# A change to a kernel

A Trainium2 kernel in raw Bass. Each change is traced through the code before it is run; then its result is given, and at the end why.

## The inputs

The reference program's inputs, by name, type and shape:

~~~text
L0_attn_u: float32 [4, 1024, 256]
L0_attn_Wq: float32 [256, 256]
L0_attn_bq: float32 [256]
L0_attn_Wk: float32 [256, 256]
L0_attn_bk: float32 [256]
L0_attn_Wv: float32 [256, 256]
L0_attn_bv: float32 [256]
L0_attn_ssm_k_kernel: float32 [256, 512]
L0_attn_ssm_k_D: float32 [256]
L0_attn_ssm_kernel: float32 [32, 512]
L0_attn_D: float32 [32]
L0_attn_Wo: float32 [256, 256]
L0_attn_bo: float32 [256]
L0_ffn_Wr: float32 [256, 8]
L0_ffn_W1: float32 [8, 256, 1024]
L0_ffn_W2: float32 [8, 1024, 256]
L0_c: float32 [4, 256]
L0_wmod: float32 [256, 1536]
~~~

## The kernel

This version passes the check below. Parts that the changes do not touch are left out, as marked.

~~~python
from contextlib import ExitStack, contextmanager
import numpy as np
import concourse.bass as bass
from concourse import mybir
ALU = mybir.AluOpType
ACT = mybir.ActivationFunctionType
AX = mybir.AxisListType
F32 = mybir.dt.float32
I32 = mybir.dt.int32
U32 = mybir.dt.uint32
F32R = mybir.dt.float32r
P = 128
B, L, D = 4, 1024, 256
TB = L // P
TILES = B * TB
DC = D // P
# ... lines 17 to 31 left out
E, F, TOPK = 8, 1024, 2
TOKENS = B * L
CAP = -(-TOKENS * TOPK * 5 // (4 * E))
SLOTS = E * CAP
FC = F // P
BLOCKS = CAP // P
NB = (4, 3, 3)
GROUPS = len(NB)
# ... lines 40 to 42 left out
PAIRS = (E - 2) // 2
WIDE = 3 * D + E
ROW = 2 * D + E
OUT_ROWS = TOKENS + CAP
LISTS = E * BLOCKS
# ... lines 48 to 58 left out
BITS = 30
LOGIT_BANK = (2, 2, 0, 1)
# ... lines 61 to 65 left out
def constants():
# ... lines 67 to 73 left out
    token = (np.arange(B)[None, None, :] * L + np.arange(TB)[None, :, None] * P + p[:, None, None]).reshape(P, TILES)
# ... lines 75 to 77 left out
    return {
# ... lines 79 to 83 left out
        "group_before": (same & (p[:, None] < p[None, :])).astype(np.float32),
        "digit_int": np.tile(np.append(4 ** np.arange(BITS // 2 - 1, -1, -1)[:, None] * np.arange(1, 4), [0, 0, 0]).astype(np.int32), (P, 1)),
        "expert_id": np.tile(np.arange(E, dtype=np.float32), (P, 1)),
        "slot_base": ((p // 16) * CAP).astype(np.float32)[:, None],
# ... lines 88 to 92 left out
    def link(self, instruction):
        self.n += 1
        instruction.then_inc(self.sem, 1)
        self.eng.wait_ge(self.sem, self.base + self.n)
# ... lines 97 to 104 left out
def adaln_block(nc, u, w_qkv, b_all, k_taps, kD, ssm, sD, w_out, Wr, W1, W2, cT, wmod, K, out):
    with ExitStack() as ctx:
        def sb(name, shape, dt=F32):
            return ctx.enter_context(nc.sbuf_tensor(name, shape, dt))
        def sem(name):
            return ctx.enter_context(nc.semaphore(name))
        qkv = sb("qkv", [P, TILES, WIDE])
        qkv_at = nc.sbuf_base - 4 * TILES * WIDE
        arena = sb("arena", [P, ARENA])
        arena_at = nc.sbuf_base - 4 * ARENA
        qkv_r = nc.alloc_sbuf_tensor_at("qkv_rounded", [P, TILES, WIDE], F32R, offset=qkv_at)
        arena_r = nc.alloc_sbuf_tensor_at("arena_rounded", [P, ARENA], F32R, offset=arena_at)
        ps = ctx.enter_context(nc.psum_tensor("ps", [P, 8, BANK], F32))
# ... lines 118 to 120 left out
        def parts_at(name, starts, shape):
            return [nc.alloc_sbuf_tensor_at(f"{name}_{part}", shape, F32R, offset=arena_at + 4 * start)
# ... lines 123 to 154 left out
        kv_buf = [region(R1 + 2048 * i, 2048).rearrange("p (t j i) -> p t j i", t=TILES, i=NJ) for i in range(2)]
        kv_parts = [parts(f"kv{i}", FT + 4096 * i, [P, 2048]) for i in range(2)]
        toep_raw = [region(start, TOEP) for start in (KK0 + 3328, MA0 + 2 * TOEP)]
        toep_parts = [parts(f"toep{i}", start, [P, TOEP]) for i, start in enumerate((KK0, MA0))]
        qy = [region(T0 + 512 * g, 512).rearrange("p (t j i) -> p t j i", t=2 * B, i=NJ) for g in range(4)]
        mod_d = region(R2, 4096).rearrange("p (b m d) -> p b m d", b=B, m=4)
        x_again = [region(FT + 2048 * i, 2048).rearrange("p (t d) -> p t d", t=TB) for i in range(2)]
        yT = region(IT, 2048).rearrange("p (c t) -> p c t", c=DC)
        h2T = [region(start, 2048).rearrange("p (c t) -> p c t", c=DC) for start in (R1, R1 + 2048, IT + 2048, IT)]
        wo_gated = region(KK0, 4 * DC * D).rearrange("p (b c n) -> p b c n", b=B, c=DC)
# ... lines 165 to 171 stand in the diff
        is_gt = region(T0 + 256, 256)
        is_eq = region(T0 + 512, 256)
        scan = region(T0 + 768, 256)
        rank = region(T0 + 1024, 256)
        keep = region(T0 + 1280, 256)
        ones_l = region(T0 + 1536, 256)
        junk = [region(T0 + start, 256) for start in (1792, 3072, 3328)]
        picked = region(T0 + 2048, 256).rearrange("p (t e) -> p t e", t=TILES)
        top_i = region(T0 + 2304, 256).bitcast(U32).rearrange("p (t e) -> p t e", t=TILES)
        gate_cols = region(T0 + 2816, 256).rearrange("p (r e b q) -> p r e b q", r=2, e=E, b=B)
        row_max, row_sum = (region(T0 + 2560 + TILES * i, TILES) for i in range(2))
        chosen = region(T0 + 2048, 512).rearrange("p (r t e) -> p r t e", r=2, t=TILES)
# ... lines 184 to 186 left out
        table = region(T0 + 3584, P + 2 * LISTS + TILES)
        lane, block_id, code, trash = (table[:, lo:hi] for lo, hi in (
            (0, P), (P, P + LISTS), (P + LISTS, P + LISTS + TILES), (P + LISTS + TILES, P + 2 * LISTS + TILES)))
# ... lines 190 to 192 left out
        code_0 = arena_r[:, KK0:KK0 + TILES * BLOCKS].rearrange("p (t n) -> p t n", n=BLOCKS)
        code_of = [arena_r[:, start:start + TILES * REST].rearrange("p (t n) -> p t n", n=REST)
                   for start in (KK0 + TILES * BLOCKS, IT)]
# ... lines 196 to 203 left out
        gate_rows, x_rows, prob_rows = (qkv[:, 16:16 + BLOCKS, lo:hi] for lo, hi in ((D, 2 * D), (2 * D, 3 * D), (3 * D, WIDE)))
        turned_marks = [region(R2 + 768 + 1024 * i, P) for i in range(2)]
        ident = sb("ident_sb", [P, P])
        group_ones = sb("group_ones_sb", [P, P])
        group_before = sb("group_before_sb", [P, P])
        sign = sb("sign_sb", [P, 2])
        eps = sb("eps", [P, 1])
        unread = sb("unread", [P, 1])
        c_sb = sb("c_sb", [P, DC, B])
        c_exp = sb("c_exp", [P, DC, B])
        siluT = sb("siluT", [P, DC, B])
        modT = sb("modT", [P, 4, DC, B])
        stats = sb("stats", [P, TB, 6])
        mean_var = sb("mean_var", [P, TB, 2])
        std = sb("std", [P, TB])
        shift = sb("shift", [P, TB])
        wr_sb = sb("wr_sb", [P, DC, E])
        sD_sb = sb("sD_sb", [HEADS, 1])
        digit_int = sb("digit_int_sb", [P, 3 * BITS // 2 + 3], I32)
        reached = sb("reached", [P, 3])
        expert_id = sb("expert_id_sb", [P, E])
        slot_base = sb("slot_base_sb", [P, 1])
        theta = sb("theta", [P, 1], I32)
        base = sb("base", [P, 3], I32)
        cand = sb("cand", [P, 3], I32)
# ... lines 229 to 236 stand in the diff
        chain_v, chain_g = sem("vector_chain"), sem("gpsimd_chain")
        idle_set, x_half_in, var_half, std_half, shift_half, h_half, wmod_late_in = (
            sem(n) for n in ("idle_set", "x_half_in", "var_half", "std_half", "shift_half", "h_half", "wmod_late_in"))
        consts_in, c_in, w_qkv_in, kk_in, kD_in, ssm_in, wmod_in, bias_in, dft_in, idft_in = (
            sem(n) for n in ("consts_in", "c_in", "w_qkv_in", "kk_in", "kD_in", "ssm_in", "wmod_in",
                             "bias_in", "dft_in", "idft_in"))
        eps_set, exp_c, siluT_ready, modT_psum, modT_ready, mod_psum, mod_read, mod_ready, mod_out = (
            sem(n) for n in ("eps_set", "exp_c", "siluT_ready", "modT_psum", "modT_ready", "mod_psum", "mod_read",
# ... lines 245 to 268 left out
        shift_ready, norm2_ready, h2_psum, h2_ready, h2T_psum, h2T_ready, logit_psum, logit_ready = (
            sem(n) for n in ("shift_ready", "norm2_ready", "h2_psum", "h2_ready", "h2T_psum", "h2T_ready",
                             "logit_psum", "logit_ready"))
        ones_ready = sem("ones_ready")
        centred, exp_done, gate_ready, gateT_psum, count_ready, count_psum, slots_ready, slotT_psum = (
            sem(n) for n in ("centred", "exp_done", "gate_ready", "gateT_psum", "count_ready",
                             "count_psum", "slots_ready", "slotT_psum"))
# ... lines 276 to 289 left out
        def rows_of(b, lo, hi):
            return tile_view[:, :, bass.ds(b, 1), lo:hi].rearrange("p t o n -> p t (o n)")
        def mod_of(table, b, m, shape):
            return table[:, bass.ds(b, 1), m, :].to_broadcast(shape)
# ... lines 294 to 311 left out
        def join_parities(dst, src):
            even, odd = (parity_tiles(src, o) for o in range(2))
            nc.vector.tensor_tensor(dst[:, 0:JR // 2], even, odd, ALU.add)
            return nc.vector.tensor_tensor(dst[:, JR // 2:JR], even, odd, ALU.subtract)
# ... lines 316 to 321 left out
        def turned_half(link):
            nc.vector.scalar_tensor_tensor(s_re[:, :, 1], s_im[:, :, 0], sign[:, 1:2], s_re[:, :, 1], ALU.mult, ALU.add)
            link(nc.vector.scalar_tensor_tensor(s_im[:, :, 1], s_re[:, :, 0], sign[:, 0:1], s_im[:, :, 1], ALU.mult, ALU.add))
        def taps_of(unit):
            return (part[:, :, columns(unit)].unsqueeze(2).to_broadcast([P, JR, 2, COLS]) for part in (kk_real, kk_imag))
        def real_products(link, unit):
            k_re, k_im = taps_of(unit)
            nc.vector.tensor_tensor(t0, k_re, s_re, ALU.mult)
            link(nc.vector.tensor_tensor(t1, k_im, s_im, ALU.mult))
        def real_difference(link):
            link(nc.vector.tensor_tensor(t0, t0, t1, ALU.subtract))
        def imaginary_products(link, unit):
            k_re, k_im = taps_of(unit)
            nc.vector.tensor_tensor(t1, k_re, s_im, ALU.mult)
            link(nc.vector.tensor_tensor(s_re, k_im, s_re, ALU.mult))
        def imaginary_sum(link):
            link(nc.vector.tensor_tensor(s_im, t1, s_re, ALU.add))
        def folded_product(dve, link, unit):
            if unit >= 3:
                dve.wait_ge(conv_psum, CT * (unit - 2))
            for parity, op in enumerate((ALU.add, ALU.subtract)):
# ... lines 343 to 359 left out
        def _(sp):
# ... lines 361 to 368 left out
            sp.dma_start(bias, b_all.to_broadcast([P, 4 * D])).then_inc(bias_in, 16)
# ... lines 370 to 375 left out
            for dst, name in ((sign, "sign"), (group_ones, "group_ones"),
                              (group_before, "group_before"), (digit_int, "digit_int"),
                              (expert_id, "expert_id"),
                              (slot_base, "slot_base")):
                sp.dma_start(dst[:], K[name]).then_inc(consts_in, 16)
            sp.dma_start(wr_sb[:], Wr.rearrange("(c p) e -> p c e", p=P)).then_inc(consts_in, 16)
# ... lines 382 to 395 left out
            for unit in range(UNITS):
                e = slice(2 * D + columns(unit).start, 2 * D + columns(unit).stop)
                for parity in range(2):
                    sp.wait_ge(conv_ready, CT * unit + CT + (parity + 1) * CT // 2)
                    for half in range(2):
                        sp.dma_start(tile_view[parity::2, half::2, unit // 2, e],
                                     k_stage[half * P // 2:(half + 1) * P // 2, parity::2, columns(unit)]).then_inc(k_turned[unit % 2], 16)
# ... lines 403 to 406 left out
            for h in range(HEADS):
# ... lines 408 to 410 left out
                if h == 1:
                    sp.dma_start(woT, w_out.rearrange("(c p) n -> p c n", p=P)).then_inc(wo_in, 16)
                    for b in range(B):
                        sp.dma_start(mod_d[:, b].rearrange("p m d -> p (m d)"),
                                     mod_dram[b:b + 1, :].to_broadcast([P, 4 * D])).then_inc(mod_d_in, 16)
                if h == 3:
                    sp.wait_ge(mod_d_in, 16 * B)
                if 4 <= h < 4 + B:
                    sp.dma_start(row_tiles[h - 4, :, :, 0:D],
                                 mod_d[:, h - 4, 3:4, :].to_broadcast(ALL)).then_inc(gates_out, 16)
# ... lines 421 to 446 left out
            for e in range(2, E):
# ... lines 448 to 450 left out
        def _(pool):
# ... lines 452 to 457 left out
            nc.gpsimd.tensor_tensor(ssm_pad[0:HEADS, TOEP - 1:TOEP], ssm_pad[0:HEADS, TOEP - 1:TOEP], sD_sb[:],
                                    ALU.add).then_inc(ssm_ready, 2)
            pool.wait_ge(w_qkv_high, 1)
            nc.gpsimd.tensor_tensor(wqkv_parts[0][1][:], wqkvT[:, 0], wqkv_parts[0][0][:].bitcast(F32),
                                    ALU.subtract).then_inc(w_qkv_low, 1)
            for b in range(B):
                for g in range(4):
                    high, low = (hT_parts[b % 2][a][:, g % 2, g // 2 * BANK:(g // 2 + 1) * BANK] for a in range(2))
                    pool.wait_ge(hT_high, 4 * b + g + 1)
                    nc.gpsimd.tensor_tensor(low, h_full[g % 2], high.bitcast(F32), ALU.subtract).then_inc(hT_low, 1)
                    if b == 0 and g == 1:
                        pool.wait_ge(kk_in, 16)
                        pool.wait_ge(kD_in, 16)
                        nc.gpsimd.tensor_tensor(kkT[0:1, 0, :], kkT[0:1, 0, :], kD_row[0:1, :], ALU.add).then_inc(kkT_ready, 1)
            with pool.Fori(0, HEADS // 2) as hh:
                for s in range(2):
                    h = hh * 2 + s
                    pool.wait_ge(toep_high, h + 1)
                    nc.gpsimd.tensor_tensor(toep_parts[s][1][:], backwards(toep_raw[s]), toep_parts[s][0][:].bitcast(F32),
                                            ALU.subtract).then_inc(toep_low, 1)
                    for g in range(4):
                        pool.wait_ge(kv_high, 4 * h + g + 1)
                        quarter = slice(512 * g, 512 * g + 512)
                        nc.gpsimd.tensor_tensor(kv_parts[s][1][:, quarter], kv_flat[s][:, quarter],
                                                kv_parts[s][0][:, quarter].bitcast(F32), ALU.subtract).then_inc(kv_low, 1)
            def weights_low(e, pieces):
                q = e % 2
                for piece in pieces:
                    pool.wait_ge(w_high, PIECES * e + piece + 1)
                    nc.gpsimd.tensor_tensor(w_piece(q, 1, piece), raw_piece(q, piece), w_piece(q, 0, piece).bitcast(F32),
                                            ALU.subtract).then_inc(w_low, 1)
# ... lines 489 to 494 left out
            def add_rows(e, g):
                for j in range(FIRST_BLOCK[g], FIRST_BLOCK[g] + NB[g]):
# ... lines 497 to 501 left out
                    nc.gpsimd.indirect_dma_start(
                        out[:, :], bass.IndirectOffsetOnAxis(ap=to_row[:, column:column + 1], axis=0),
                        y_sb[column % RING], None, compute_op=ALU.add).then_inc(added[column % RING], 16)
# ... lines 505 to 511 left out
            for e in range(E):
                for g in range(GROUPS):
                    if e + 1 < E:
                        weights_low(e + 1, (PIECES_OF if e else PIECES_OF_FIRST)[g])
                    add_rows(e, g)
                    if e + 1 < E:
# ... lines 518 to 524 left out
        def _(act):
# ... lines 526 to 537 left out
            def normalize_x(b):
                act.wait_ge(var_ready, b + 1)
                first = TB // 2 if b == 0 else 0
                nc.scalar.activation(std[:, first:TB], mean_var[:, first:TB, 1], ACT.Sqrt, bias=eps[:]).then_inc(std_ready, 1)
                act.wait_ge(x_shift_ready, b + 1)
                scaled_rows(b, range(first, TB)).then_inc(h_ready, 1)
            def h_high(b, pieces=range(4)):
                for g in pieces:
                    half, dc = g // 2, g % 2
                    act.wait_ge(h_full_ready, 4 * b + g + 1)
                    copy(hT_parts[b % 2][0][:, dc, half * BANK:(half + 1) * BANK], h_full[g % 2]).then_inc(hT_high, 1)
# ... lines 549 to 561 left out
            for half in range(2):
                act.wait_ge(kk_spec_psum, half + 1)
                nc.scalar.activation(kk_parity[:, 1024 * half:1024 * half + 1024],
                                     ps[:, 2 * half:2 * half + 2].rearrange("p a n -> p (a n)"),
# ... lines 566 to 605 left out
            def normalize(b):
# ... lines 607 to 609 left out
                for half in range(2):
                    for t in range(half * TB // 2, (half + 1) * TB // 2):
                        last = nc.scalar.activation(tile_view[:, t, b, 2 * D:3 * D], tile_view[:, t, b, D:2 * D], ACT.Identity,
                                                    scale=std[:, t:t + 1], bias=shift[:, t:t + 1])
                    last.then_inc(norm2_ready, 1)
            def h2_turned(b):
                for g in range(4):
                    half, dc = g // 2, g % 2
                    act.wait_ge(h2T_psum, 4 * b + g + 1)
                    nc.scalar.activation(h2T[b][:, dc, half * BANK:(half + 1) * BANK], ps[:, 2 + g % 2], ACT.Identity,
# ... lines 620 to 626 stand in the diff
                    act.wait_ge(h2_psum, 4 * b + m + 1)
                    copy(tile_view[:, 2 * m:2 * m + 2, b, 2 * D:3 * D],
                         ps[:, 6 + m % 2].rearrange("p (t d) -> p t d", t=2)).then_inc(h2_ready, 1)
            act.wait_ge(consts_in, 16 * 7)
            copy(group_ones_r, group_ones[:]).then_inc(ones_ready, 1)
            y_turned(0)
            y_turned(1)
            normalize(0)
            for b in range(B):
# ... lines 636 to 652 left out
            for k, width in enumerate((BLOCKS, REST)):
                act.wait_ge(mark_psum, k + 1)
                copy(turned_marks[k][0:width, :], ps[0:width, 4 + k, 0:P]).then_inc(mark_copied, 1)
# ... lines 656 to 659 left out
            def groups(pair, ks):
                for k in ks:
                    e, g, n, kb, local = at(pair, k)
                    width = NB[g] * P
                    for f in range(FC):
                        act.wait_ge(hid_psum, FC * n + f + 1)
                        nc.scalar.activation(hid_parts[0][:, BANK * f:BANK * f + width], ps[:, f % 4, 0:width],
# ... lines 667 to 688 left out
        def _(dve):
            chain = Chain(dve, chain_v)
            link = chain.link
            def tt(o, a, b_, op):
                return nc.vector.tensor_tensor(o, a, b_, op)
# ... lines 694 to 700 left out
            def finish_stats(b):
                if b >= 1:
                    dve.wait_ge(h_ready, b)
                first = TB // 2 if b == 0 else 0
                for t in range(first, TB):
# ... lines 706 to 708 left out
                link(nc.vector.reciprocal(std[:, first:TB], std[:, first:TB]))
                dve.wait_ge(var_ready, b + 1)
                nc.vector.scalar_tensor_tensor(shift[:, first:TB], mean_var[:, first:TB, 0], -1.0, std[:, first:TB],
                                               ALU.mult, ALU.mult).then_inc(x_shift_ready, 1)
                dve.wait_ge(x_shift_ready, b + 1)
            def first_half_stats():
# ... lines 715 to 722 left out
                link(nc.vector.reciprocal(std[:, 0:TB // 2], std[:, 0:TB // 2]))
                dve.wait_ge(var_half, 1)
                nc.vector.scalar_tensor_tensor(shift[:, 0:TB // 2], mean_var[:, 0:TB // 2, 0], -1.0, std[:, 0:TB // 2],
                                               ALU.mult, ALU.mult).then_inc(shift_half, 1)
                dve.wait_ge(shift_half, 1)
            def h_rows(b, pieces=range(4)):
                for g in pieces:
# ... lines 730 to 733 left out
                    nc.vector.tensor_scalar(h_full[g % 2], ps[:, g], modT[:, 2, dc, b:b + 1], modT[:, 0, dc, b:b + 1],
                                            ALU.mult, ALU.add).then_inc(h_full_ready, 1)
            def clamp(m):
                v = mod_row[0:B, m * D:(m + 1) * D]
                link(nc.vector.tensor_scalar(clamp_b[0:B, :], v, -1.0, None, ALU.mult))
                nc.vector.tensor_scalar(clamp_a[0:B, :], v, 0.0, 2.0, ALU.is_ge, ALU.mult)
                link(tt(clamp_b[0:B, :], clamp_b[0:B, :], v, ALU.max))
                nc.vector.tensor_scalar_max(clamp_b[0:B, :], clamp_b[0:B, :], 0.25)
                link(nc.vector.tensor_scalar_add(clamp_a[0:B, :], clamp_a[0:B, :], -1.0))
                link(tt(v, clamp_a[0:B, :], clamp_b[0:B, :], ALU.mult))
# ... lines 744 to 752 left out
            def taps_joined():
# ... lines 754 to 756 left out
                for dst, part in ((kk_real, real), (kk_imag, imag)):
                    last = join_parities(dst.unsqueeze(2), kk_parity_view[:, part])
                link(last)
                dve.sem_inc(taps_ready, 1)
            def qkv_rows(b, t):
                dve.wait_ge(qkv_psum, TB * b + t + 1)
                bank = 4 + 2 * (t % 2)
                tt(qkv[:, t * B + b, 0:3 * D], ps[:, bank:bank + 2].rearrange("p a n -> p (a n)")[:, 0:3 * D], bias[:, 0:3 * D],
                   ALU.add).then_inc(qkv_ready, 1)
# ... lines 766 to 804 left out
            link(nc.vector.reciprocal(c_exp[:], c_exp[:]))
            tt(siluT[:], c_sb[:], c_exp[:], ALU.mult).then_inc(siluT_ready, 1)
# ... lines 807 to 817 left out
            tt(wqkv_parts[1][1][:], wqkvT[:, 1], wqkv_parts[1][0][:].bitcast(F32), ALU.subtract).then_inc(w_qkv_low, 1)
# ... lines 819 to 863 left out
            def first_products(h, b):
                k_i = tile_view[:, :, b, h * NJ + 2 * D:(h + 1) * NJ + 2 * D].unsqueeze(2).to_broadcast([P, TB, NJ, NJ])
                v_j = tile_view[:, :, b, h * NJ + D:(h + 1) * NJ + D].unsqueeze(3).to_broadcast([P, TB, NJ, NJ])
                return tt(kv_buf[h][:, b::B], k_i, v_j, ALU.mult)
            def products(h, s):
                for g in range(4):
                    tiles = slice(8 * g, 8 * g + 8)
                    k_i = qkv[:, tiles, bass.ds(h * NJ + 2 * D, NJ)].unsqueeze(2).to_broadcast([P, 8, NJ, NJ])
                    v_j = qkv[:, tiles, bass.ds(h * NJ + D, NJ)].unsqueeze(3).to_broadcast([P, 8, NJ, NJ])
                    tt(kv_buf[s][:, tiles], k_i, v_j, ALU.mult).then_inc(kv_ready, 1)
            def gate_and_sum(h, s):
                for g in range(4):
                    tiles = slice(8 * g, 8 * g + 8)
                    q_i = qkv[:, tiles, bass.ds(h * NJ, NJ)].unsqueeze(2).to_broadcast([P, 8, NJ, NJ])
                    dve.wait_ge(mix_psum, 4 * h + g + 6)
                    tt(qy[g], ps[:, 4 * s + g].rearrange("p (t j i) -> p t j i", t=8, i=NJ), q_i,
                       ALU.mult).then_inc(mix_read, 1)
                    dve.wait_ge(mix_read, 4 * h + g + 1 + 8)
                    dve.sem_inc(waited, 1)
                    nc.vector.tensor_reduce(qkv[:, tiles, bass.ds(h * NJ, NJ)],
                                            qy[g], AX.X, ALU.add).then_inc(head_summed, 1)
# ... lines 885 to 899 left out
            tt(bo_gated, bias[:, 3 * D:4 * D].unsqueeze(1).to_broadcast([P, B, D]), mod_d[:, :, 0, :], ALU.mult).then_inc(bo_ready, 1)
            gate_and_sum(HEADS - 2, 0)
            for b in range(B):
                tt(wo_gated[:, b], woT, mod_d[:, b, 0:1, :].to_broadcast([P, DC, D]), ALU.mult).then_inc(wo_ready, 1)
            gate_and_sum(HEADS - 1, 1)
            def add_bias(b):
                dve.wait_ge(bo_ready, 1)
                dve.wait_ge(x_again_in[b % 2], 16 * (b // 2 + 1))
                tt(x_again[b % 2], x_again[b % 2], bo_gated[:, b:b + 1, :].to_broadcast(ALL), ALU.add).then_inc(x_ready, 1)
            def residual(b):
# ... lines 910 to 912 left out
                tt(rows_of(b, D, 2 * D), att, x_again[b % 2], ALU.add).then_inc(x2_ready, 1)
# ... lines 914 to 919 left out
                for t in range(TB):
                    last = nc.vector.bn_aggr(mean_var[:, t, :], stats[:, t, :])
                last.then_inc(var2_ready, 1)
                dve.wait_ge(std2_ready, b + 1)
                link(nc.vector.reciprocal(std[:], std[:]))
                dve.wait_ge(var2_ready, b + 1)
                nc.vector.scalar_tensor_tensor(shift[:], mean_var[:, :, 0], -1.0, std[:], ALU.mult, ALU.mult).then_inc(shift_ready, 1)
                dve.wait_ge(shift_ready, b + 1)
# ... lines 928 to 952 stand in the diff
                for which, op in ((lower, ALU.min), (total, ALU.max)):
                    last = tt(which, index[:, :, 0], index[:, :, 1], op)
                link(last)
                for which, mask in ((lower, first), (total, second)):
                    last = tt(of_row(mask, b), ids, which.unsqueeze(2).to_broadcast(ROUTES), ALU.is_equal)
# ... lines 958 to 967 stand in the diff
            residual(0)
            residual(1)
            for b in range(B):
                if b == B - 1:
                    choose_experts(b - 1)
                if b + 2 < B:
                    add_bias(b + 2)
                centre_logits(b)
# ... lines 976 to 979 left out
            nc.vector.tensor_copy(count[:, 3:4], eps[:])
            nc.vector.memset(theta[:], 0)
            nc.vector.memset(ones_l, 1.0)
# ... lines 983 to 985 left out
            link(nc.vector.tensor_copy(gate_l, ps[:, 0, 0:256]))
            with chain.loop(BITS // 2 // ROUNDS, 4 * ROUNDS) as turn:
                for i in range(ROUNDS):
                    n = turn * ROUNDS + i
                    link(tt(cand[:], base[:], accepted[:].to_broadcast([P, 3]), ALU.bitwise_or))
                    for d in range(3):
                        last = nc.vector.tensor_scalar(junk[d], gate_l, cand[:, d:d + 1].bitcast(F32), None, ALU.is_ge, ALU.add,
                                                       accum_out=count[:, d:d + 1])
                    last.then_inc(count_ready, 1)
                    link(tt(theta[:], theta[:], accepted[:], ALU.bitwise_or))
                    tt(base[:], theta[:].to_broadcast([P, 3]), digit_int[:, bass.ds(n * 3 + 3, 3)], ALU.bitwise_or)
                    dve.wait_ge(count_psum, n + 1)
                    link(nc.vector.scalar_tensor_tensor(reached[:], ps[:, 1, 0:3], float(CAP), cand[:].bitcast(F32),
                                                        ALU.is_ge, ALU.mult))
# ... lines 1000 to 1022 stand in the diff
                src = ps[:, 2, par * P:(par + 1) * P].rearrange("p (e b q) -> p q b e", e=E, b=B)
                last = nc.vector.tensor_copy(dst, src)
            link(last)
            link(tt(chosen, slot_t.unsqueeze(1).to_broadcast([P, 2, TILES, E]), both, ALU.mult))
            link(nc.vector.tensor_reduce(slot, chosen, AX.X, ALU.add))
            link(nc.vector.tensor_scalar(slot_hi, slot, 1.0 / P, -(P + 1) / 2 / P, ALU.mult, ALU.add))
            link(nc.vector.tensor_scalar_add(slot_hi, slot_hi, MAGIC))
            link(nc.vector.tensor_scalar_add(slot_hi, slot_hi, -MAGIC))
            link(nc.vector.scalar_tensor_tensor(slot_lo, slot_hi, -float(P), slot, ALU.mult, ALU.add))
            dve.wait_ge(table_in, 16)
            def mark_codes(dst, r, lo, hi):
                shape = [P, TILES, hi - lo]
                link(tt(dst, block_id[:, lo:hi].unsqueeze(1).to_broadcast(shape), slot_hi[:, r].unsqueeze(2).to_broadcast(shape),
                        ALU.is_equal))
                tt(dst, dst.bitcast(F32), code.unsqueeze(2).to_broadcast(shape), ALU.mult).then_inc(codes_ready, 1)
            def mark_lanes(r, c):
                if r:
                    dst, shape = lane_second[:, 4 * c:4 * c + 4], [P, 4, 2, P]
                    lanes = lane.unsqueeze(1).unsqueeze(1).to_broadcast(shape)
                    slots = slot_lo[:, 1, 8 * c:8 * c + 8].rearrange("p (t o) -> p t o", o=2).unsqueeze(3).to_broadcast(shape)
                else:
                    dst, shape = lane_first[:, 8 * c:8 * c + 8], [P, 8, P]
                    lanes = lane.unsqueeze(1).to_broadcast(shape)
                    slots = slot_lo[:, 0, 8 * c:8 * c + 8].unsqueeze(2).to_broadcast(shape)
                tt(dst, lanes, slots, ALU.is_equal).then_inc(lanes_ready, 1)
            def row_numbers(v, lo, hi):
                late, none = after_half[:, lo:hi], unused[:, lo:hi]
                nc.vector.tensor_scalar(late, v, 0.0, -1.0, ALU.is_gt, ALU.mult)
                link(nc.vector.scalar_tensor_tensor(none, v, 0.0, trash[:, lo:hi], ALU.is_equal, ALU.mult))
                nc.vector.scalar_tensor_tensor(from_row[:, lo:hi], v, float(HALF_ROWS), late, ALU.add, ALU.add).then_inc(from_ready, 1)
                link(tt(none, none, late, ALU.add))
                nc.vector.scalar_tensor_tensor(to_row[:, lo:hi], v, float(HALF_ROWS), none, ALU.add, ALU.add).then_inc(to_ready, 1)
            def weights_low(pieces):
                for piece in pieces:
                    dve.wait_ge(w_high, piece + 1)
                    tt(w_piece(0, 1, piece), raw_piece(0, piece), w_piece(0, 0, piece).bitcast(F32), ALU.subtract).then_inc(w_low, 1)
# ... lines 1059 to 1070 left out
            def turned(n):
                for dc in range(DC):
                    dve.wait_ge(xeT_high, DC * n + dc + 1)
                    tt(xeT_parts[1][dc], ps[:, 6 + dc], xeT_parts[0][dc].bitcast(F32), ALU.subtract).then_inc(xeT_low, 1)
            def second_choices():
                mark_codes(code_of[1], 1, BLOCKS, LISTS)
            def rest_of_rows():
                dve.wait_ge(code_psum, 3)
                dve.wait_ge(rest_copied, 1)
                link(tt(code_rest[:, 0:REST], code_rest[:, 0:REST], ps[:, 3, 0:REST], ALU.add))
                row_numbers(code_rest[:, 0:REST], BLOCKS, LISTS)
            def groups(pair, ks):
                for k in ks:
                    e, g, n, kb, local = at(pair, k)
                    width = NB[g] * P
                    for f in range(FC):
                        dve.wait_ge(hid_high, FC * n + f + 1)
                        nc.vector.scalar_tensor_tensor(hid_parts[1][:, BANK * f:BANK * f + width], ps[:, f % 4, 0:width], 0.0,
                                                       hid_parts[0][:, BANK * f:BANK * f + width].bitcast(F32),
                                                       ALU.max, ALU.subtract).then_inc(hid_low, 1)
# ... lines 1091 to 1094 left out
                    for t in range(NB[g]):
                        i, block = (local + t) % RING, FIRST_BLOCK[g] + t
                        dve.wait_ge(ye_part, kb + t + 1)
                        nc.vector.scalar_tensor_tensor(y_sb[i], ps[:, 4 + (local + t) % 2, 0:D], prob_rows[:, block, bass.ds(e, 1)],
                                                       y_sb[i], ALU.mult, ALU.add).then_inc(ye_sum, 1)
                        dve.wait_ge(ye_sum, kb + t + 1)
                        tt(y_sb[i], y_sb[i], gate_rows[:, block], ALU.mult).then_inc(ye_ready, 1)
# ... lines 1102 to 1109 left out
        def _(pe):
            mm, transpose = nc.tensor.matmul, nc.tensor.transpose
            pe.wait_ge(idle_set, 1)
            for _ in range(5):
                mm(ps[:, 7, :], idle[:, 0:P], idle, start=True, stop=True)
            pe.wait_ge(siluT_ready, 1)
            pe.wait_ge(wmod_in, 16)
            def modulation_columns(i, w, lo):
                for dc in range(DC):
                    for c in range(DC):
                        last = mm(modT_ps[:, i, dc], w[:, c, lo + dc * P:lo + (dc + 1) * P], siluT[:, c, :],
# ... lines 1121 to 1124 left out
            def late_modulation():
# ... lines 1126 to 1129 left out
                for a in range(2):
                    for c in range(DC):
                        last = mm(ps[0:B, 1 + a, :], siluT[:, c, :], wmod_b[:, c, a * BANK:(a + 1) * BANK],
                                  start=c == 0, stop=c == DC - 1)
                    last.then_inc(mod_psum, 1)
            def taps_spectrum():
# ... lines 1136 to 1138 left out
                for j in range(JP):
                    for parity in range(2):
                        for c in range(parity, CT, 2):
                            last = mm(ps[:, j, parity * D:(parity + 1) * D], dft[:, c, j * P:(j + 1) * P], kkT[:, c, :],
# ... lines 1143 to 1145 left out
            def h_transposes(b, pieces=range(4)):
# ... lines 1147 to 1154 left out
                for g in pieces:
                    half, dc = g // 2, g % 2
                    if b >= 1:
                        pe.wait_ge(h_full_ready, 4 * (b - 1) + g + 1)
                    for t in range(4):
                        last = transpose(ps[:, g, t * P:(t + 1) * P],
                                         x_buf[b % 2][:, half * 4 + t, dc * P:(dc + 1) * P], ident[:])
                    last.then_inc(hT_psum, 1)
            def qkv_products(b, tiles):
                pe.wait_ge(hT_low, 4 * b + 2 * (tiles[0] // (TB // 2)) + 2)
                for tb in tiles:
                    bank = 4 + 2 * (tb % 2)
                    if b >= 1 or tb >= 2:
                        pe.wait_ge(qkv_ready, TB * b + tb - 1)
                    in_order = slice(tb * P, (tb + 1) * P)
                    every_other = slice(tb // 2 * 2 * P + tb % 2, tb // 2 * 2 * P + 2 * P, 2)
                    for lo, hi, times in ((0, 512, in_order), (512, 768, every_other)):
                        for dc in range(DC):
                            for i, (a, x) in enumerate(PASSES):
                                last = mm(ps[:, bank + lo // BANK, 0:hi - lo], hT_parts[b % 2][a][:, dc, times],
                                          wqkv_parts[dc][x][:, lo:hi], start=dc == 0 and i == 0, stop=dc == DC - 1 and i == 2)
# ... lines 1176 to 1179 left out
            for _ in range(FILL_FIRST):
                mm(ps[:, 7, :], idle[:, 0:P], idle, start=True, stop=True)
            pe.wait_ge(w_qkv_low, 2)
            def forward(unit):
# ... lines 1184 to 1186 left out
                for j in range(JP):
                    pe.wait_ge(spec_ready, JP * unit + j + 1)
                    for parity in range(2):
                        for c in range(parity, CT, 2):
                            e = slice(2 * D + columns(unit).start, 2 * D + columns(unit).stop)
                            halves = tile_view[:, c::CT, b, e]
                            last = mm(ps[:, j, parity * D:(parity + 1) * D].rearrange("p (h e) -> p h e", h=2),
                                      dft[:, c, j * P:(j + 1) * P], halves, start=c == parity, stop=c == CT - 2 + parity)
                    last.then_inc(spec_psum, 1)
            def inverse(unit):
                pe.wait_ge(qkv_ready, TB * B)
                for i, c in enumerate(BY_PARITY):
# ... lines 1199 to 1201 left out
                    for j in range(JP):
                        last = mm(ps[:, 4 + c, 0:D].rearrange("p (h e) -> p h e", h=2), idft[:, j, c * P:(c + 1) * P],
# ... lines 1204 to 1235 left out
            for _ in range(FILL_HEADS):
                mm(ps[:, 0, 0:P], group_ones[:], ident[:], start=True, stop=True)
            with pe.Fori(0, HEADS // 2) as hh:
                for s in range(2):
                    h = hh * 2 + s
                    pe.wait_ge(toep_low, h + 1)
                    for g in range(4):
# ... lines 1243 to 1245 left out
                        for o in range(OFFS):
                            lo = max(2 * g, o)
                            if lo <= 2 * g + 1:
                                steps.append((o, lo))
                        for n, (o, lo) in enumerate(steps):
                            cnt = (2 * g + 2 - lo) * B
                            src = slice((lo - o) * B * 64, (lo - o) * B * 64 + cnt * 64)
                            for i, (a, x) in enumerate(PASSES):
                                last = mm(ps[:, 4 * s + g, (lo - 2 * g) * B * 64:BANK],
# ... lines 1255 to 1257 left out
            def y_transposes(b):
                for g in range(4):
# ... lines 1260 to 1264 left out
                    for t in range(4):
                        tb = (g % 2) * 4 + t
                        last = transpose(ps[:, g % 2, t * P:(t + 1) * P],
                                         tile_view[:, tb, b, (g // 2) * P:(g // 2 + 1) * P], ident[:])
                    last.then_inc(yT_psum, 1)
            def attention_out(b):
                pe.wait_ge(yT_ready, 4 * b + 4)
                pe.wait_ge(wo_ready, b + 1)
                if b >= 1:
                    pe.wait_ge(x2_ready, b)
                else:
                    pe.wait_ge(mix_read, 4 * HEADS + 8)
                for tb in range(TB):
                    for cc in range(DC):
                        last = mm(ps[:, 4 + tb // 2, (tb % 2) * D:(tb % 2 + 1) * D], yT[:, cc, tb * P:(tb + 1) * P],
                                  wo_gated[:, b, cc, :], start=cc == 0, stop=cc == DC - 1)
# ... lines 1281 to 1287 stand in the diff
                        pe.wait_ge(norm2_ready, 2 * b + half + 1)
                    if g >= 2:
                        pe.wait_ge(h2T_ready, 4 * b + g - 1)
                    for t in range(4):
                        last = transpose(ps[:, 2 + g % 2, t * P:(t + 1) * P],
                                         tile_view[:, half * 4 + t, b, 2 * D + dc * P:2 * D + (dc + 1) * P], ident[:])
                    last.then_inc(h2T_psum, 1)
            def router(b):
                for tb in range(TB):
                    if tb % 4 == 0:
                        pe.wait_ge(h2T_ready, 4 * b + tb // 2 + 2)
# ... lines 1299 to 1305 stand in the diff
            for b in range(B):
                h2_transposes(b)
                if b + 2 < B:
                    y_transposes(b + 2)
                router(b)
                if b + 2 < B:
                    attention_out(b + 2)
            pe.wait_ge(gate_ready, B)
            for par in range(2):
                cols = gate_cols[:, par].rearrange("p e b q -> p (e b q)")
                last = transpose(ps[:, 0, par * P:(par + 1) * P], cols, ident[:])
            last.then_inc(gateT_psum, 1)
            def rows_back(n):
# ... lines 1319 to 1321 left out
                for t in range(2):
                    for dc in range(DC):
                        last = transpose(ps[:, 6 + m % 2, t * D + dc * P:t * D + (dc + 1) * P],
                                         h2T[b][:, dc, (2 * m + t) * P:(2 * m + t + 1) * P], ident[:])
                last.then_inc(h2_psum, 1)
            rows_back(0)
            pe.wait_ge(ones_ready, 1)
            for i in range(BITS // 2):
                pe.wait_ge(count_ready, i + 1)
# ... lines 1331 to 1340 stand in the diff
            last.then_inc(slotT_psum, 1)
            def mark_rows(bank, codes, lanes, width, by_chunk):
                for t in range(TILES):
                    if by_chunk and t % 8 == 0:
                        pe.wait_ge(lanes_ready, t // 8 + 1)
                    end = mm(ps[:, bank, 0:width], lanes(t), codes[:, t], start=t == 0, stop=t == TILES - 1)
                end.then_inc(code_psum, 1)
            def mark_rows_turned(k, bank, codes, width, by_chunk):
                for t in range(TILES):
                    if by_chunk and t % 8 == 0:
                        pe.wait_ge(lanes_ready, t // 8 + 1)
                    end = mm(ps[0:width, bank, 0:P], codes[:, t], lane_first[:, t], start=t == 0, stop=t == TILES - 1)
                end.then_inc(mark_psum, 1)
                pe.wait_ge(mark_copied, k + 1)
                transpose(ps[:, bank, 2 * P:2 * P + width], turned_marks[k][0:width, :], ident[0:width, 0:width]).then_inc(code_psum, 1)
# ... lines 1356 to 1368 left out
            def groups(pair, ks):
                for k in ks:
                    e, g, n, kb, local = at(pair, k)
                    q, width = k // GROUPS % 2, NB[g] * P
# ... lines 1373 to 1375 left out
                    for f in range(FC):
# ... lines 1377 to 1380 left out
                        for dc in range(DC):
                            for i, (a, x) in enumerate(PASSES):
                                last = mm(ps[:, f % 4, 0:width], w1_parts[q][a][:, dc * F + f * P:dc * F + (f + 1) * P],
                                          xeT_parts[x][dc][:, 0:width],
# ... lines 1385 to 1390 left out
                    for t in range(NB[g]):
                        bank = 4 + (local + t) % 2
                        if ks is not FIRST or local + t >= 2:
                            pe.wait_ge(ye_sum, kb + t - 1)
                        for f in range(FC):
# ... lines 1396 to 1398 left out
                            mm(ps[:, bank].rearrange("p (a d) -> p a d", a=2), high, w2_parts[q][:, :, f], start=f == 0, stop=False)
                            last = mm(ps[:, bank, 0:D], low, w2_parts[q][:, 0, f], start=False, stop=f == FC - 1)
# ... lines 1401 to 1444 left out
~~~

## The check

Each version is built for the chip and then run in the instruction-level simulator with its race detector on. The run must end, and the outputs must be finite and agree with the reference within bounds. A version can fail by a data race, a semaphore race, a deadlock, NaN or inf, wrong values, a read of memory that it has not written, or a refusal by the build. The simulator fills memory that was never written with NaN and refuses most reads of bytes that still belong to an earlier tile.

## Change 1, to the kernel above

~~~diff
--- before.py
+++ after.py
@@ -165,7 +165,7 @@
         bo_gated = region(T0 + 3072, B * D).rearrange("p (b n) -> p b n", b=B)
         group_ones_r = arena_r[:, KK0 + 3968:KK0 + 3968 + P]
         routing = region(MA0, 2048).rearrange("p (a t e) -> p a t e", a=8, t=TILES)
-        logits, _, top_v, top_f, first, second, routed, slot_t = (routing[:, a] for a in range(8))
+        logits, centred_l, top_v, top_f, first, second, routed, slot_t = (routing[:, a] for a in range(8))
         both = routing[:, 4:6]
         probs = qkv[:, :, 3 * D:WIDE]
         gate_l = region(T0, 256)
@@ -229,8 +229,9 @@
         accepted = sb("accepted", [P, 1], I32)
         count = sb("count", [P, 4], F32R)
         need = sb("need", [P, 1])
-        row_total = sb("row_total", [P, 1])
-        before = sb("before", [P, 1])
+        before = sb("before", [P, 2])
+        row_counts = sb("row_counts", [P, 2])
+        limit = sb("limit", [P, 1])
         mod_dram = nc.dram_tensor("mod_scratch", [B, 4 * D], F32)
         ssm_dram = nc.dram_tensor("ssm_scratch", [HEADS, PAD], F32)
         row_dram = nc.dram_tensor("row_scratch", [TOKENS, ROW], F32)
@@ -620,7 +621,7 @@
                                          scale=modT[:, 3, dc, b:b + 1], bias=modT[:, 1, dc, b:b + 1]).then_inc(h2T_ready, 1)
             def exponentials(b):
                 act.wait_ge(centred, b + 1)
-                of_row = [v.rearrange("p (t b) e -> p t b e", b=B)[:, :, b] for v in (probs, logits)]
+                of_row = [v.rearrange("p (t b) e -> p t b e", b=B)[:, :, b] for v in (probs, centred_l)]
                 nc.scalar.activation(*of_row, ACT.Exp).then_inc(exp_done, 1)
             def h2_rows(b):
                 for m in range(4):
@@ -928,25 +929,31 @@
             def of_row(v, b):
                 return v.rearrange("p (t b) e -> p t b e", b=B)[:, :, b] if len(v.shape) == 3 else v.rearrange("p (t b) -> p t b", b=B)[:, :, b]
             ROUTES = [P, TB, E]
+            def tiles_of(b, half):
+                return range((half * TB // 2) * B + b, (half + 1) * TB // 2 * B, B)
+            def logits_in(b, half):
+                row = of_row(logits, b)[:, half * TB // 2:(half + 1) * TB // 2]
+                width = TB // 2 * E
+                dve.wait_ge(logit_psum, 2 * b + half + 1)
+                nc.vector.tensor_copy(row, ps[:, LOGIT_BANK[b], half * width:(half + 1) * width].rearrange(
+                    "p (t e) -> p t e", e=E)).then_inc(logit_ready, 1)
+                dve.wait_ge(logit_ready, 2 * b + half + 1)
+                for t in tiles_of(b, half):
+                    last = nc.vector.max(top_v[:, t, :], logits[:, t, :])
+                link(last)
+            def top_two(b, half):
+                for t in tiles_of(b, half):
+                    last = nc.vector.max_index(top_i[:, t, :], top_v[:, t, :], logits[:, t, :])
+                return last
             def centre_logits(b):
-                row, greatest = of_row(logits, b), of_row(row_max, b)
-                dve.wait_ge(logit_psum, b + 1)
-                nc.vector.tensor_copy(row, ps[:, LOGIT_BANK[b], 0:TB * E].rearrange("p (t e) -> p t e", t=TB)).then_inc(logit_ready, 1)
-                dve.wait_ge(logit_ready, b + 1)
-                link(nc.vector.tensor_reduce(greatest, row, AX.X, ALU.max))
-                tt(row, row, greatest.unsqueeze(2).to_broadcast(ROUTES), ALU.subtract).then_inc(centred, 1)
+                logits_in(b, 0)
+                top_two(b, 0)
+                logits_in(b, 1)
+                tt(of_row(centred_l, b), of_row(logits, b), of_row(top_v, b)[:, :, 0:1].to_broadcast(ROUTES),
+                   ALU.subtract).then_inc(centred, 1)
+                link(top_two(b, 1))
             def choose_experts(b):
                 prob, total, lower = of_row(probs, b), of_row(row_sum, b), of_row(row_max, b)
-                dve.wait_ge(exp_done, b + 1)
-                link(nc.vector.tensor_reduce(total, prob, AX.X, ALU.add))
-                link(nc.vector.reciprocal(total, total))
-                link(tt(prob, prob, total.unsqueeze(2).to_broadcast(ROUTES), ALU.mult))
-                for t in range(b, TILES, B):
-                    last = nc.vector.max(top_v[:, t, :], probs[:, t, :])
-                link(last)
-                for t in range(b, TILES, B):
-                    last = nc.vector.max_index(top_i[:, t, :], top_v[:, t, :], probs[:, t, :])
-                link(last)
                 index = of_row(top_f, b)
                 link(nc.vector.tensor_copy(index, of_row(top_i, b)))
                 ids = expert_id[:].unsqueeze(1).to_broadcast(ROUTES)
@@ -958,10 +965,14 @@
                 link(last)
                 gate, mark = of_row(picked, b), of_row(routed, b)
                 link(tt(mark, of_row(first, b), of_row(second, b), ALU.add))
+                dve.wait_ge(exp_done, b + 1)
+                link(nc.vector.tensor_reduce(total, prob, AX.X, ALU.add))
+                link(nc.vector.reciprocal(total, total))
+                link(tt(prob, prob, total.unsqueeze(2).to_broadcast(ROUTES), ALU.mult))
                 link(tt(gate, prob, mark, ALU.mult))
-                link(nc.vector.tensor_scalar_add(mark, mark, -1.0))
                 for r in range(2):
-                    last = tt(gate_cols[:, r, :, b].rearrange("p e q -> p q e"), gate[:, r::2], mark[:, r::2], ALU.add)
+                    last = nc.vector.scalar_tensor_tensor(gate_cols[:, r, :, b].rearrange("p e q -> p q e"), mark[:, r::2], -1.0,
+                                                          gate[:, r::2], ALU.add, ALU.add)
                 last.then_inc(gate_ready, 1)
             add_bias(0)
             add_bias(1)
@@ -1000,23 +1011,21 @@
                     link(nc.vector.tensor_reduce(accepted[:].bitcast(F32), reached[:], AX.X, ALU.max))
             link(tt(theta[:], theta[:], accepted[:], ALU.bitwise_or))
             th = theta[:].bitcast(F32)
-            nc.vector.tensor_scalar(is_gt, gate_l, th, None, ALU.is_gt, ALU.add,
-                                    accum_out=count[:, 0:1]).then_inc(count_ready, 1)
-            link(nc.vector.tensor_scalar(is_eq, gate_l, th, None, ALU.is_equal, ALU.add, accum_out=row_total[:]))
+            nc.vector.tensor_scalar(is_gt, gate_l, th, None, ALU.is_gt, ALU.add, accum_out=row_counts[:, 0:1])
+            link(nc.vector.tensor_scalar(is_eq, gate_l, th, None, ALU.is_equal, ALU.add, accum_out=row_counts[:, 1:2]))
+            link(nc.vector.tensor_copy(count[:, 0:1], row_counts[:, 0:1]))
+            nc.vector.tensor_scalar_add(limit[:], slot_base[:], float(CAP)).then_inc(count_ready, 1)
+            dve.wait_ge(count_ready, BITS // 2 + 1)
+            nc.vector.tensor_tensor_scan(scan, ones_l, is_gt, 0.0, ALU.mult, ALU.add)
+            link(nc.vector.tensor_tensor_scan(keep, ones_l, is_eq, 0.0, ALU.mult, ALU.add))
             dve.wait_ge(count_psum, BITS // 2 + 1)
-            link(nc.vector.tensor_scalar(need[:], ps[:, 1, 0:1], -1.0, float(CAP), ALU.mult, ALU.add))
-            nc.vector.tensor_tensor_scan(scan, ones_l, is_eq, 0.0, ALU.mult, ALU.add).then_inc(count_ready, 1)
-            dve.wait_ge(count_ready, BITS // 2 + 2)
-            dve.wait_ge(count_psum, BITS // 2 + 2)
-            link(nc.vector.tensor_copy(before[:], ps[:, 1, 0:1]))
-            link(nc.vector.scalar_tensor_tensor(rank, scan, before[:], is_eq, ALU.add, ALU.subtract))
-            link(nc.vector.scalar_tensor_tensor(rank, rank, need[:], is_eq, ALU.is_lt, ALU.mult))
-            link(tt(keep, is_gt, rank, ALU.add))
-            link(nc.vector.tensor_tensor_scan(scan, ones_l, keep, 0.0, ALU.mult, ALU.add))
-            nc.vector.tensor_copy(row_total[:], scan[:, 255:256]).then_inc(count_ready, 1)
-            dve.wait_ge(count_psum, BITS // 2 + 3)
-            link(nc.vector.tensor_scalar(before[:], ps[:, 1, 0:1], slot_base[:], None, ALU.add))
-            nc.vector.scalar_tensor_tensor(rank, scan, before[:], keep, ALU.add, ALU.mult).then_inc(slots_ready, 1)
+            link(nc.vector.tensor_scalar(before[:], ps[:, 1, 4:6], slot_base[:], None, ALU.add))
+            nc.vector.tensor_copy(need[:], ps[:, 1, 0:1])
+            link(nc.vector.scalar_tensor_tensor(rank, scan, before[:, 0:1], is_gt, ALU.add, ALU.mult))
+            link(tt(before[:, 1:2], before[:, 1:2], need[:], ALU.add))
+            link(nc.vector.scalar_tensor_tensor(keep, keep, before[:, 1:2], is_eq, ALU.add, ALU.mult))
+            link(nc.vector.scalar_tensor_tensor(keep, keep, limit[:], keep, ALU.is_le, ALU.mult))
+            tt(rank, rank, keep, ALU.add).then_inc(slots_ready, 1)
             dve.wait_ge(slotT_psum, 1)
             for par in range(2):
                 dst = slot_t.rearrange("p (q r b) e -> p q r b e", r=2, b=B)[:, :, par]
@@ -1281,7 +1290,7 @@
                 last.then_inc(attn_psum, 1)
             def h2_transposes(b):
                 if 1 <= b < B - 1:
-                    pe.wait_ge(logit_ready, b)
+                    pe.wait_ge(logit_ready, 2 * b)
                 for g in range(4):
                     half, dc = g // 2, g % 2
                     if dc == 0:
@@ -1299,7 +1308,8 @@
                     for cc in range(DC):
                         last = mm(ps[:, LOGIT_BANK[b], tb * E:(tb + 1) * E], h2T[b][:, cc, tb * P:(tb + 1) * P], wr_sb[:, cc, :],
                                   start=cc == 0, stop=cc == DC - 1)
-                last.then_inc(logit_psum, 1)
+                    if tb % 4 == 3:
+                        last.then_inc(logit_psum, 1)
             for b in range(2):
                 y_transposes(b)
                 attention_out(b)
@@ -1331,10 +1341,8 @@
                 mm(ps[:, 1, 0:4], group_ones_r, count[:], start=True, stop=True).then_inc(count_psum, 1)
                 rows_back(i + 1)
             pe.wait_ge(count_ready, BITS // 2 + 1)
-            mm(ps[:, 1, 0:4], group_ones_r, count[:], start=True, stop=True).then_inc(count_psum, 1)
-            for n in (2, 3):
-                pe.wait_ge(count_ready, BITS // 2 + n)
-                mm(ps[:, 1, 0:1], group_before[:], row_total[:], start=True, stop=True).then_inc(count_psum, 1)
+            mm(ps[:, 1, 0:4], group_ones_r, count[:], start=True, stop=True)
+            mm(ps[:, 1, 4:6], group_before[:], row_counts[:], start=True, stop=True).then_inc(count_psum, 1)
             pe.wait_ge(slots_ready, 1)
             for par in range(2):
                 last = transpose(ps[:, 2, par * P:(par + 1) * P], rank[:, par * P:(par + 1) * P], ident[:])
~~~

### Trace

**Step 1. Hunks in order.**
- H1: routing slot 1 is named `centred_l`.
- H2: `row_total` is removed, `before` becomes [P,2], and `row_counts` [P,2] and `limit` [P,1] are new.
- H3: Exp on ScalarE reads `centred_l`.
- H4: `centre_logits` is split into halves. `logit_psum` and `logit_ready` count two per b. `max` and `max_index` run on `logits`, which VectorE copies from `ps[:, LOGIT_BANK[b]]`.
- H5: the softmax and the `exp_done` wait move later, and the −1 is fused into the `gate_cols` write.
- H6: slot assignment is rewritten. It touches `count_ready`, `count_psum`, `ps[:, 1, 0:1]` and `ps[:, 1, 4:6]`, and `keep` now holds a scan.
- H7: `h2_transposes` waits `logit_ready, 2 * b`.
- H8: `router` increments `logit_psum` at tb=3 and tb=7.
- H9: two matmuls into bank 1 share one `count_psum` increment.

**Step 2. H4 and H8, counts and indices.** For b=0 the increments at tb=3 and tb=7 give 1 and 2, and VectorE waits `2*b+half+1` = 1, 2. For b=2 the waits are 5, 6, and for b=3 they are 7, 8. These match.

`width` = 4·8 = 32, so half 0 reads columns 0:32 (tb 0..3) and half 1 reads 32:64. `tiles_of(0,0)` = range(0,16,4) = 0,4,8,12. `tiles_of(3,1)` = range(19,32,4) = 19,23,27,31. These equal t·B+b for the same rows, so the indices hold.

**Step 3. H4 and H8, the PSUM bank.** Is the half-0 copy ordered against the matmuls for tb 4..7?

`router` writes `ps[:, LOGIT_BANK[b], tb * E:(tb + 1) * E]` for all tb, in one bank on all 128 partitions. For b=0 that is bank 2. Before the change the copy waited for the last matmul of the row. Now `dve.wait_ge(logit_psum, 1)` passes after tb=3, and `tensor_copy` reads bank 2, columns 0:32.

TensorE goes on to tb=4. Its only printed wait there is `pe.wait_ge(h2T_ready, 4 * b + tb // 2 + 2)`, value 4 for b=0. ScalarE raises that semaphore in `h2_turned` after `h2T_psum`, and neither depends on VectorE's copy. No `logit_ready` wait stands between tb=3 and tb=4. The printed kernel shows the loop body running from that wait straight into `for cc`.

The reverse order is also missing, because the copy needs only value 1, not 2. The tb=4..7 matmuls therefore write bank 2, columns 32:64, with no ordering against VectorE's read of columns 0:32.

The Trainium skill, "PSUM — Partial Sum Buffer", states that two engines on one bank × quadrant collide even at disjoint columns, and that the guard must be by bank, not address. The same pair recurs for b=1 (bank 2), b=2 (bank 0) and b=3 (bank 1). This is an unordered TensorE write against a VectorE read in one bank.

**Step 4. The same read against ScalarE.** `h2_turned` reads `ps[:, 2 + g % 2]`. For b=0 the tb=0 matmul waits `h2T_ready` ≥ 2, and ScalarE's g=2 read of bank 2 raises the value 3. For b=0 and b=1 the logit bank is 2.

In the order printed, `h2_transposes(0)` writes g=2 into `ps[:, 2, 0:512]` before `router(0)` writes `ps[:, 2, 0:32]`. With only value 2 awaited, those matmuls would overwrite data ScalarE has yet to read. The passing code survives this, so a further wait must exist or ScalarE's schedule differs; those deciding lines, 636 to 652, are left out. The finding of step 3 does not rest on them.

**Step 5. H7.** For b=1, `logit_ready` ≥ 2 means both copies of row 0 out of bank 2 are done. For b=2, ≥ 4 covers row 1. The doubled count is matched. The VectorE waits `logit_ready, 2*b+half+1` follow their own increments one for one.

**Step 6. VectorE chain in `centre_logits`.**
- `max` reads `logits` after the `logit_ready` wait, and `link(last)` closes `top_v` before `max_index`.
- `top_two(b, 0)` is unlinked. It writes `top_i`, which is first read in `choose_experts`, after `link(top_two(b, 1))`.
- The subtraction reads `top_v[..., 0:1]` of both halves after both links, and writes `centred_l` for row b.
- ScalarE reads that row after `centred` ≥ b+1, so the new name is written before its first read.
- `both = routing[:, 4:6]` and `slot_t` (slot 7) do not overlap slot 1.

The top two logits are the top two probabilities, so the values are preserved.

**Step 7. H5.** `total` is used as scratch for the larger index, then overwritten by `tensor_reduce` after `link(last)` of the `is_equal` ops. `lower` (`row_max`) is now written by the `min` before any read. `prob` is read after `exp_done` ≥ b+1. The fused op gives (mark − 1) + gate, the earlier value, with `mark` and `gate` both linked.

**Step 8. H6 and H9, counts.** BITS//2 = 15, so the loop leaves `count_ready` = 15 and `count_psum` = 15. The `limit` instruction raises `count_ready` to 16. It is issued after the linked copy into `count[:, 0:1]`, which follows the linked `is_eq` op, so `row_counts` and `count` are complete. TensorE waits 16, issues two matmuls and raises `count_psum` to 16, which VectorE awaits. No wait at 17 or 18 remains on either side.

The Trainium skill, "TensorE: Matmul & The Clock Gate", states that matmuls finish in program order, so the single increment covers both. The second `start=True` clears written-bits only, and columns 0:4 keep their data. The overwrite of `count[:, 0:1]` follows VectorE's wait on `count_psum` 15 in the last loop trip.

**Step 9. H6, neighbours and values.**
- `need` is written unlinked, and the linked `rank` op follows before `need` is read.
- `before[:, 1:2]` is linked before its use as a pointer scalar.
- `limit` is closed by `dve.wait_ge(count_ready, 16)`.
- `scan` is unlinked but is followed by the linked `keep` scan.

Greater gates get base + before + scan, from 1 up to G. Ties get base + G + tie rank and are kept while ≤ base + CAP, which is the old condition rank < CAP − G in 1-based form. The two masks are disjoint and the slots are distinct, so the order changes but the kept set does not. All `count[:]` columns are written: 1:3 by the loop and 3 from `eps`. Each op takes one PSUM tensor input, and the space growth is a few bytes.

**Step 10. Weighing.** The counts, indices and values close, so no deadlock or wrong value is expected from them. The open fault is step 3: the half-0 `tensor_copy` out of `ps[:, LOGIT_BANK[b]]` has no ordering against `router`'s tb=4..7 matmuls into the same bank, first at b=0, bank 2. The missing order holds on every schedule. The forecast is a data race reported as a PSUM bank conflict.

Verdict before the run: it fails with a data race (chance of passing: 10 in 100).

### Result

The version failed with a data race.

~~~text
PsumBankConflict: PSUM bank conflict (core 0): DVE READ(ps) and the earlier PE WRITE(ps) both use PSUM bank 2, partitions 0-31, and nothing orders them: the earlier instruction is PE instruction #2421 and engine DVE is only synchronized with PE instructions through #2413.
Prior Instruction I-5627 :  PE Matmult out=[dt.float32@ps_set+1080:[[4096, 128], [1, 8]]] in=[dt.float32@wr_sb_set+8:[[16, 128], [1, 8]], dt.float32@arena_set+1920:[[27648, 128], [1, 128]]] start_tensor_calc=False stop_tensor_calc=True tile_size=(128, 128) tile_position=(0, 0)  update:S[logit_psum]++1
Current Instruction I-3141 : DVE TensorCopy wait:S[logit_psum]>=1 out=[dt.float32@arena_set+20480:[[27648, 128], [32, 4], [1, 8]]] in=[dt.float32@ps_set+1024:[[4096, 128], [1, 32]]]  update:S[logit_ready]++1
  Fil
~~~

## Trying a fix

Step 3 found it: `ps_set+1080` is bank 2, column 56, so `router(0)` at tb=7, eight PE instructions after #2413 (tb=3), the signal I-3141 awaits. PE must await the half-0 copy before tb=4; one wait in `router` serves every row and keeps the halves.

~~~diff
--- before.py
+++ after.py
@@ -1306,4 +1306,6 @@
                     if tb % 4 == 0:
                         pe.wait_ge(h2T_ready, 4 * b + tb // 2 + 2)
+                    if tb == TB // 2:
+                        pe.wait_ge(logit_ready, 2 * b + 1)
                     for cc in range(DC):
                         last = mm(ps[:, LOGIT_BANK[b], tb * E:(tb + 1) * E], h2T[b][:, cc, tb * P:(tb + 1) * P], wr_sb[:, cc, :],
~~~

Half 0 raises `logit_ready` to 2b+1, so tb=4..7 follow its read; half 1 already waits for tb=7. Increment 2b+2 needs the tb=7 signal, so it follows the new wait. In the printed order, the vector work ahead of `centre_logits(b)` needs nothing from PE after tb=3, so a deadlock looks unlikely. Left-out lines 976 to 979 and the earlier writes to `top_i` and `centred_l` remain the risk of a hidden second fault. Chance of passing: 83 in 100.

The patched version passed the check.

The pass confirms that the wait orders the half-0 copy ahead of tb=4..7 and that no deadlock or second fault follows; the patched version was not run on a chip. The patch cures the fault and keeps the halves. It gives up the overlap of that copy with the row's last four matmul pairs; the half-0 `max` and `max_index` may still overlap them.

## Why change 1 failed

The rule is that two engines may not use one PSUM bank × quadrant unordered, even at disjoint columns. It comes from the Trainium skill, "PSUM — Partial Sum Buffer". Before the change, the single increment after tb=7 protected the copy.

A run on a chip could go wrong too (not run): the same page states that such accesses, when they overlap in time, raise `PSUM_COLLISION` and mostly give the reader wrong data.

The trace in hindsight. Step 3 decided it, and the reported pair is the one it named for b=0. Its recurrence for b=1 to 3 follows from the code; no run reported it separately.

Step 4 rested on left-out lines. It passed over `y_transposes(b + 2)`, which stands between `h2_transposes(b)` and `router(b)` for b=0 and b=1, and whose left-out lines likely hold the ordering wait. The patched version keeps `pe.wait_ge(h2T_ready, 4 * b + tb // 2 + 2)` and bank 2 for those rows, so that doubt is no fault for the checker. It also keeps the code of steps 7 to 9.

To carry over. When a semaphore increment is moved earlier so that a reader can start on part of a matmul result, check which PSUM bank the remaining matmuls write. Disjoint columns of one bank × quadrant still need a wait, or the rest must go to another bank, or to other quadrants, where no other engine's access is left unordered with them.
